# First sweep: plain fp32 matmuls for part of the tiles, remainders moved from Pool to Vector, and a new column order per row

A Trainium2 kernel in raw Bass, reviewed for correctness before it was run.

## The reference

~~~python
import numpy as np
import jax
import jax.numpy as jnp
def _softmax(x, axis=-1):
    return jax.nn.softmax(x, axis=axis)
def _gelu(x):
    return jax.nn.gelu(x, approximate=True)
def _silu(x):
    return jax.nn.silu(x)
def _sigmoid(x):
    return jax.nn.sigmoid(x)
def _layernorm(x, axis=-1, eps=1e-05):
    m = jnp.mean(x, axis=axis, keepdims=True)
    v = jnp.var(x, axis=axis, keepdims=True)
    return (x - m) / jnp.sqrt(v + eps)
def _scatter_add(tgt, idx, src, axis=0):
    return tgt.at[idx].add(src)
def _segment_sum(src, seg, n):
    return jax.ops.segment_sum(src, seg, n)
kernel_name = 'mk_adj_resnorm_d4_adj_r2_9172c1'
def setup_inputs(seed: int=0):
    np.random.seed(seed)
    _w = jnp.asarray
    def _rec_inputs():
        import jax
        import jax.numpy as jnp
        _gk = jax.random.key(seed)
        x = -0.000929 + 1 * jax.random.normal(jax.random.fold_in(_gk, 1), (4096, 128), jnp.float32)
        _w = (1.0 + jnp.arange(4096, dtype=jnp.float32)) ** (-0.5)
        _w = _w / _w.mean()
        _pij = jnp.clip(0.00390625 * _w[:, None] * _w[None, :], 0.0, 1.0)
        _a = jax.random.uniform(jax.random.fold_in(_gk, 2), (4096, 4096)) < _pij
        _a = jnp.logical_or(_a, jnp.eye(4096, dtype=bool))
        _af = _a.astype(jnp.float32)
        _af = _af * jax.random.uniform(jax.random.fold_in(_gk, 3), (4096, 4096), jnp.float32, 0.05, 1)
        adj = _af
        return (x, adj)
    x, adj = _rec_inputs()
    def _L0_gnn_setup():
        import jax, jax.numpy as jnp
        import numpy as np
        N = 4096
        F_IN = 128
        F_OUT = 128
        key = jax.random.key(seed)
        k1, k2, k3, k4, k5 = jax.random.split(key, 5)
        x = jax.random.normal(k1, (N, F_IN), dtype=jnp.float32)
        adj = jax.random.uniform(k2, (N, N), dtype=jnp.float32)
        kernel = jax.random.normal(k3, (F_IN, F_OUT), dtype=jnp.float32) * 0.05
        bias = jax.random.normal(k4, (F_OUT,), dtype=jnp.float32) * 0.05
        beta = jax.random.uniform(k5, (N,), dtype=jnp.float32)
        return {'x': x, 'adj': adj, 'kernel': kernel, 'bias': bias, 'beta': beta}
    _L0_gnn_all = _L0_gnn_setup()
    _L0_gnn_in = {k: v for k, v in _L0_gnn_all.items() if k in ('kernel', 'bias', 'beta')}
    del _L0_gnn_all
    def _L1_gnn_setup():
        import jax, jax.numpy as jnp
        import numpy as np
        N, D_IN, F1, F2, D_OUT = (5000, 128, 20, 20, 128)
        def _gcn(h, adj, W, b):
            return adj @ (h @ W) + b
        key = jax.random.key(seed)
        ks = jax.random.split(key, 8)
        x = jax.random.normal(ks[0], (N, D_IN), dtype=jnp.float32)
        adj = jax.random.uniform(ks[1], (N, N), dtype=jnp.float32)
        def glorot(k, fi, fo):
            s = 1.0 / np.sqrt(fi)
            return jax.random.uniform(k, (fi, fo), dtype=jnp.float32, minval=-s, maxval=s)
        W1 = glorot(ks[2], D_IN, F1)
        b1 = jnp.zeros((F1,), jnp.float32)
        W2 = glorot(ks[3], F1, F2)
        b2 = jnp.zeros((F2,), jnp.float32)
        W3 = glorot(ks[4], F2, D_OUT)
        b3 = jnp.zeros((D_OUT,), jnp.float32)
        return {'x': x, 'adj': adj, 'W1': W1, 'b1': b1, 'W2': W2, 'b2': b2, 'W3': W3, 'b3': b3}
    _L1_gnn_all = _L1_gnn_setup()
    _L1_gnn_in = {k: v for k, v in _L1_gnn_all.items() if k in ('W1', 'b1', 'W2', 'b2', 'W3', 'b3')}
    del _L1_gnn_all
    def _L2_gnn_setup():
        import jax, jax.numpy as jnp
        import numpy as np
        OVERFLOW_MARGIN = 1e-08
        N, D, OUT = (4096, 128, 128)
        key = jax.random.key(seed)
        k1, k2, k3 = jax.random.split(key, 3)
        values = jax.random.normal(k1, (N, D), dtype=jnp.float32)
        adjacency = jax.random.uniform(k2, (N, N), dtype=jnp.float32)
        W = jax.random.normal(k3, (D, OUT), dtype=jnp.float32) * 0.05
        b = jnp.zeros((OUT,), dtype=jnp.float32)
        return {'values': values, 'adjacency': adjacency, 'W': W, 'b': b}
    _L2_gnn_all = _L2_gnn_setup()
    _L2_gnn_in = {k: v for k, v in _L2_gnn_all.items() if k in ('W', 'b')}
    del _L2_gnn_all
    def _L3_gnn_setup():
        import jax, jax.numpy as jnp
        import numpy as np
        N = 4096
        D = 128
        def _xavier(key, shape):
            fan_in, fan_out = shape
            limit = float(np.sqrt(6.0 / (fan_in + fan_out)))
            return jax.random.uniform(key, shape, jnp.float32, -limit, limit)
        key = jax.random.key(seed)
        kH, kA, k1, k2, k3, k4 = jax.random.split(key, 6)
        return {'H': jax.random.normal(kH, (N, D), jnp.float32), 'adj': jax.random.uniform(kA, (N, N), jnp.float32), 'W_l': _xavier(k1, (D, D)), 'W_r': _xavier(k2, (D, D)), 'W_h': _xavier(k3, (D, D)), 'W_g': _xavier(k4, (D, D)), 'gamma': jnp.zeros((1,), jnp.float32)}
    _L3_gnn_all = _L3_gnn_setup()
    _L3_gnn_in = {k: v for k, v in _L3_gnn_all.items() if k in ('W_l', 'W_r', 'W_h', 'W_g', 'gamma')}
    del _L3_gnn_all
    return {'x': x, 'adj': adj, 'L0_gnn_kernel': _L0_gnn_in['kernel'], 'L0_gnn_bias': _L0_gnn_in['bias'], 'L0_gnn_beta': _L0_gnn_in['beta'], 'L1_gnn_W1': _L1_gnn_in['W1'], 'L1_gnn_b1': _L1_gnn_in['b1'], 'L1_gnn_W2': _L1_gnn_in['W2'], 'L1_gnn_b2': _L1_gnn_in['b2'], 'L1_gnn_W3': _L1_gnn_in['W3'], 'L1_gnn_b3': _L1_gnn_in['b3'], 'L2_gnn_W': _L2_gnn_in['W'], 'L2_gnn_b': _L2_gnn_in['b'], 'L3_gnn_W_l': _L3_gnn_in['W_l'], 'L3_gnn_W_r': _L3_gnn_in['W_r'], 'L3_gnn_W_h': _L3_gnn_in['W_h'], 'L3_gnn_W_g': _L3_gnn_in['W_g'], 'L3_gnn_gamma': _L3_gnn_in['gamma']}
def reference(x, adj, L0_gnn_kernel, L0_gnn_bias, L0_gnn_beta, L1_gnn_W1, L1_gnn_b1, L1_gnn_W2, L1_gnn_b2, L1_gnn_W3, L1_gnn_b3, L2_gnn_W, L2_gnn_b, L3_gnn_W_l, L3_gnn_W_r, L3_gnn_W_h, L3_gnn_W_g, L3_gnn_gamma):
    import jax
    import jax.numpy as jnp
    def _L0_gnn_ref(x, adj, kernel, bias, beta):
        import jax, jax.numpy as jnp
        import numpy as np
        N = 4096
        F_IN = 128
        F_OUT = 128
        inv_deg = 1.0 / (jnp.sum(adj, axis=1) + beta)
        agg = adj @ x + beta[:, None] * x
        out = inv_deg[:, None] * agg @ kernel + bias
        return out
    def _L1_gnn_ref(x, adj, W1, b1, W2, b2, W3, b3):
        import jax, jax.numpy as jnp
        import numpy as np
        N, D_IN, F1, F2, D_OUT = (5000, 128, 20, 20, 128)
        def _gcn(h, adj, W, b):
            return adj @ (h @ W) + b
        h = jax.nn.relu(_gcn(x, adj, W1, b1))
        h = jax.nn.relu(_gcn(h, adj, W2, b2))
        h = jax.nn.relu(_gcn(h, adj, W3, b3))
        return jax.nn.relu(h + x)
    def _L2_gnn_ref(values, adjacency, W, b):
        import jax, jax.numpy as jnp
        import numpy as np
        OVERFLOW_MARGIN = 1e-08
        N, D, OUT = (4096, 128, 128)
        fc_sc = values @ W + b
        d = jnp.sum(adjacency, axis=1)
        d_inv_sqrt = 1.0 / (jnp.sqrt(d) + OVERFLOW_MARGIN)
        laplacian = adjacency * d_inv_sqrt[:, None] * d_inv_sqrt[None, :]
        return laplacian @ fc_sc
    def _L3_gnn_ref(H, adj, W_l, W_r, W_h, W_g, gamma):
        import jax, jax.numpy as jnp
        import numpy as np
        N = 4096
        D = 128
        def _xavier(key, shape):
            fan_in, fan_out = shape
            limit = float(np.sqrt(6.0 / (fan_in + fan_out)))
            return jax.random.uniform(key, shape, jnp.float32, -limit, limit)
        H_l = H @ W_l
        H_r = H @ W_r
        S = H_l @ H_r.T
        beta = jax.nn.softmax(S, axis=-1)
        B = beta @ H
        O = B @ W_h @ W_g
        return adj @ H + gamma * O
    x = _layernorm(x + _L0_gnn_ref(x, adj, L0_gnn_kernel, L0_gnn_bias, L0_gnn_beta), axis=-1)
    x = _layernorm(x + _L1_gnn_ref(x, adj, L1_gnn_W1, L1_gnn_b1, L1_gnn_W2, L1_gnn_b2, L1_gnn_W3, L1_gnn_b3), axis=-1)
    x = _layernorm(x + _L2_gnn_ref(x, adj, L2_gnn_W, L2_gnn_b), axis=-1)
    x = _layernorm(x + _L3_gnn_ref(x, adj, L3_gnn_W_l, L3_gnn_W_r, L3_gnn_W_h, L3_gnn_W_g, L3_gnn_gamma), axis=-1)
    return x
_drawn_inputs = setup_inputs
def setup_inputs(seed=0):
    import zlib
    import numpy as np
    out = dict(_drawn_inputs(seed))
    spreads = {'L1_gnn_b1': (0.0, 0.1),
     'L1_gnn_b2': (0.0, 0.8),
     'L1_gnn_b3': (0.0, 0.8),
     'L2_gnn_b': (0.0, 0.1)}
    factors = {'L0_gnn_beta': 8.0}
    for name, (base, spread) in spreads.items():
        noise = np.random.default_rng([zlib.crc32(name.encode()), seed]).standard_normal(out[name].shape)
        drawn = base * np.exp(spread * noise) if base else spread * noise
        out[name] = jnp.asarray(drawn.astype(out[name].dtype))
    for name, factor in factors.items():
        out[name] = (out[name] * factor).astype(out[name].dtype)
    return out
~~~

## The kernel before

This version passed the check below.

Parts that the change does not touch are left out, as marked.

~~~python
from contextlib import ExitStack
import numpy as np
from collections import namedtuple
import concourse.bass as bass
from concourse import mybir
F32 = mybir.dt.float32
F32R = mybir.dt.float32r
ALU = mybir.AluOpType
ACT = mybir.ActivationFunctionType
AX_X = mybir.AxisListType.X
P = 128
N = 4096
D = 128
H = 20
HA = H + 1
NB = N // P
CB = 4
CW = CB * P
NC = NB // CB
GB = 2
NG = NB // GB
TW = GB * CW
NSWEEP = 6
NARROW = (1, 2, 3)
FLAT = (0, 1, 2, 3)
S4, S5 = 4, 5
RAW = 8
HL = 4
XP = 4
EPS = 1e-5
SQRT_GUARD = 1e-8
GQ = N // CW
KP = NB // 2
PW = 2 * CW
NT = GQ * KP
SUB_AT = 18
EXP_AT = 19
LAG = 21
RING = 22
SPLIT = tuple(range(1, KP, 2))
NSPLIT = len(SPLIT)
STAGES = {
# ... lines 43 to 50 left out
ORDER = (tuple(range(NC)), tuple(reversed(range(NC))), tuple(range(NC)), tuple(reversed(range(NC))))
AHEAD = (1, 2, 2)
LATE = (0, 1, 2, 3)
FILL = {4: (4, 5), 5: (5,)}
KEPT = tuple((c, c + 1) if c + 1 < NC else (c, c - 1) for c in range(NC))
Item = namedtuple("Item", "d h kept fused seq")
def row(s, r):
    return ORDER[s][r] if s in FLAT else r
def joined(s, c, d):
    return s < len(AHEAD) and used(s, c, d) and ORDER[s].index(c) - ORDER[s].index(d) >= AHEAD[s]
def used(s, c, d):
    return s == 0 or not joined(s - 1, c, d)
def held(s, c, d):
    return d in KEPT[c] and not (s == 0 and c in LATE)
def order_of(s, c):
    mine = [d for d in range(NC) if used(s, c, d) and not (s == 1 and d in FILL.get(c, ()))]
    if s == 0:
        last = [d for d in mine if c > 0 and d in KEPT[c] and d != c - 1] + [d for d in mine if d == c - 1]
    else:
        last = [d for d in (c + 1, c - 1, c) if d in mine and d in KEPT[c]]
        if s == 1:
            mine.reverse()
    mine = [d for d in mine if d not in last] + last
    newest = ORDER[s - 1][-1] if s > 0 else None
    if s > 0 and c in ORDER[s][:2]:
        mine = [d for d in mine if d != newest] + [d for d in mine if d == newest]
    if s in (1, 2) and c == ORDER[s][2]:
        mine = {1: [6, 7], 2: [1, 0, 3, 2]}[s]
    return mine
def plan():
    items, seq = {}, 0
    for s in FLAT:
        for r, c in enumerate(ORDER[s]):
            here = []
            for d in order_of(s, c):
                for h in range(CB // GB):
                    streamed = not held(s, c, d)
                    here.append(Item(d, h, not streamed, joined(s, c, d), seq if streamed else None))
                    seq += streamed
            items[s, r] = here
    return items, seq
ITEMS, T_WIDE = plan()
PLAIN = [[n for n, i in enumerate(ITEMS[0, c]) if not i.fused] for c in range(NC)]
POOL_LO = ((1, 2, 4, 6, 7, 9, 11, 12, 14), (0, 2, 3, 5, 7, 8, 10, 12, 13, 15), (0, 2, 4, 6, 8, 10, 11, 13, 15),
           (0, 2, 4, 6, 8, 10, 12, 14), (0, 2, 4, 6, 8, 10, 12, 14), (0, 3, 6, 9, 12, 15), (1, 5, 9, 13), (1, 5, 9, 13))
def first_counts():
    split, joint, at = {}, {}, 0
    for c in range(NC):
        for n, i in enumerate(ITEMS[0, c]):
            at += 1
            split[c, n] = at
            if i.fused and i.h == 1:
                at += 1
                joint[c, n - 1] = joint[c, n] = at
    return split, joint, at
SPLIT_AT, JOINT_AT, BASE_0 = first_counts()
T_FIRST = sum(not i.kept for c in range(NC) for i in ITEMS[0, c])
def sums_through(c, n):
    return sum(len(PLAIN[q]) - 1 for q in range(c)) + max(PLAIN[c].index(n), 1)
def lo_through(c, n):
    by_pool = n in POOL_LO[c]
    return by_pool, sum((m in POOL_LO[q]) == by_pool for q in range(c + 1) for m in range(NG) if (q, m) <= (c, n))
DVE_LO = sum(m not in POOL_LO[c] for c in range(NC) for m in range(NG))
STORES = [(s, r) for s in FLAT for r in range(NC) if any(i.fused for i in ITEMS[s, r])]
def row_end(s, r):
    return [(q, t) for q, t in sorted(ITEMS) if q == 0 or ITEMS[q, t][-1].kept].index((s, r)) + 1
def stored(s, c):
    return STORES.index((s, ORDER[s].index(c))) + 1 if (s, ORDER[s].index(c)) in STORES else 0
def same_bank(s, r):
    return max((n + 1 for n, (q, t) in enumerate(STORES) if (q, t) < (s, r) and t % 2 == r % 2), default=0)
def build(nc, adj_s, x_dram, beta_in, ident_in, comb_in, w, out):
    with ExitStack() as ctx:
        def sb(name, shape, dt=F32, on=ctx):
            return on.enter_context(nc.sbuf_tensor(name, shape, dt))
        def bank(name):
            return ctx.enter_context(nc.psum_tensor(name, [P, CW], F32))
# ... lines 127 to 216 left out
        acc01 = ctx.enter_context(nc.psum_tensor("acc01", [P, PW], F32))
        acc = [acc01[:, 0:CW], acc01[:, CW:PW]]
        rs01 = ctx.enter_context(nc.psum_tensor("rs01", [P, PW], F32))
        e0, e1 = bank("e0"), bank("e1")
        e23 = ctx.enter_context(nc.psum_tensor("e23", [P, PW], F32))
        e2, e3 = e23[:, 0:CW], e23[:, CW:PW]
        ahead = [rs01[:, 0:CW], rs01[:, CW:PW]]
        free_banks = (e0, e1)
        def sem(name):
            return ctx.enter_context(nc.semaphore(name))
        past_wait = sem("past_wait")
        first_in = sem("first_in")
        const_in, memset_done, out_done = sem("const_in"), sem("memset_done"), sem("out_done")
        x_in = [sem(f"x_in{i}") for i in range(XP)]
        raw_in = [sem(f"raw_in{i}") for i in range(RAW)]
        res_in = sem("res_in")
        x_hi_done, x_lo_done = sem("x_hi_done"), sem("x_lo_done")
        lo_pool_done = sem("lo_pool_done")
        sums_done = sem("sums_done")
        fill_mm, fill_done = sem("fill_mm"), sem("fill_done")
        hi_done, lo_done, pe_tile, pe_acc, sum_done = sem("hi_done"), sem("lo_done"), sem("pe_tile"), sem("pe_acc"), sem("sum_done")
        st_hi_done, st_lo_done = sem("st_hi_done"), sem("st_lo_done")
        st5_hi_done, st5_lo_done = sem("st5_hi_done"), sem("st5_lo_done")
        late_in = [sem(f"late_in{c}") for c in LATE]
        S = {k: sem(f"s_{k}") for k in STAGES}
        (wt_mm, wt_done, wt_mean, wt_scaled, wt_centred, qk_mm, qk_done, q_mm, q_hi_done,
         q_lo_done, k_hi_done, k_lo_done, v1_done, vh_done, vl_done, s_mm, s_copied, s_maxed,
         folded, mt_mm, m4_done, diag_done, row_mm, subbed, exped, ph_done, pl_done, pv_mm,
         bt_done, out_mm, lrec_done, lg_done, o1_done, o2_done, sa_done, ga_done, mva_done, fin_ve,
         fin_std, fin_rc, fin_nmr, fin_x, fin_xa, fin_xp, l_mm) = (sem(n) for n in (
# ... lines 247 to 257 left out
        def over_blocks(ap, n=CB):
            return ap.unsqueeze(1).broadcast_to([P, n, D])
        def chunks(eng, step):
            for s in range(NSWEEP):
                if s in FLAT:
# ... lines 263 to 267 left out
                with eng.Fori(0, (NC - 2) // 2) as i:
                    step(s, i * 2 + 2, 0)
                    step(s, i * 2 + 3, 1)
        def first(c):
            return isinstance(c, int) and c == 0
        def before(s, c):
            return (s - 1, NC - 1) if first(c) else (s, c - 1)
        def wide_no(s, c, g):
            return c * NG + ((s - S4) * NC * NG + g)
        def tile_no(s, c, g):
            return BASE_0 - T_FIRST + T_WIDE + wide_no(s, c, g)
        def hi_no(s, c, g):
            return NC * NG + wide_no(s, c, g)
        def lo_no(s, c, g):
            return DVE_LO + wide_no(s, c, g)
        def ring_through(seq):
            return BASE_0 - T_FIRST + seq + 1
        def group_no(s, c, g):
            return NG - 1 - g if s == S4 and first(c) else g
        def slot_no(s, c, g):
            return (T_WIDE + g) % RAW
        def landed(s, c, g):
            return c * (16 * NG // RAW) + 16 * ((T_WIDE + (s - S4) * NC * NG + g) // RAW + 1)
        def wait_slot(sp, s, c, g):
            if s == S4 and first(c) and g < RAW:
                sp.wait_ge(pe_tile, ring_through(T_WIDE - RAW + g))
            else:
                sp.wait_ge(lo_done, lo_no(s, c, g) - (RAW - 1))
        def wait_ring(sp, seq):
            t = seq - RAW
            if t < 0:
                return
            for c in range(NC):
                for n, i in enumerate(ITEMS[0, c]):
                    if i.seq == t:
                        wait_lo(sp, c, n)
                        if i.fused:
                            sp.wait_ge(pe_tile, JOINT_AT[c, n])
                        else:
                            sp.wait_ge(sum_done, sums_through(c, n))
                        return
            sp.wait_ge(pe_tile, ring_through(t))
        def wait_lo(eng, c, n):
            by_pool, count = lo_through(c, n)
            eng.wait_ge(lo_pool_done if by_pool else lo_done, count)
        def wait_row(eng, s, r):
            if s > 0 and not ITEMS[s, r][-1].kept:
                eng.wait_ge(pe_tile, ring_through(ITEMS[s, r][-1].seq))
            else:
                eng.wait_ge(pe_acc, row_end(s, r))
        def kept_tile(c, d, h):
            n = 2 * KEPT[c].index(d) + h
            region, base = {7: (kept_v, 0), 6: (kept_s, 0), 5: (kept_l, 0), 4: (kept_t, 0), 3: (kept_t, 4),
                            2: (kept_e, 0), 1: (kept_late, 0), 0: (kept_x, 0)}[c]
            return region[:, base + n, :]
        def tile_of(s, r, i):
            return kept_tile(row(s, r), i.d, i.h) if i.kept else raw[:, i.seq % RAW, :]
        def wait_tile(eng, s, r, i):
            c = row(s, r)
            if not i.kept:
                eng.wait_ge(raw_in[i.seq % RAW], 16 * (i.seq // RAW + 1))
            elif s == 0:
                eng.wait_ge(res_in, 64 * (c - len(LATE) + 1))
            elif s == 1 and c in LATE:
                eng.wait_ge(late_in[c], 64)
        def group(t, g):
            return t[:, g * GB * D:(g + 1) * GB * D]
# ... lines 335 to 354 left out
        TURNED = {r: [q for q in range(NC) if (q + 1 if q > 3 else q + 2) == r] for r in range(NC)}
        S4_PREPARED = {0: 2, 1: 1, 14: 0}
        LN_PARTS = ((0, 16), (16, 24), (24, NB))
        LN_SCALES = (NT - 34, NT - 4)
        POOL_LN = {NT - 53: (0, 3), NT - 51: (3, 6), NT - 49: (6, 9), NT - 47: (9, 12), NT - 45: (12, 14), NT - 43: (14, 16),
                   NT - 15: (16, 18), NT - 13: (18, 20), NT - 11: (20, 22), NT - 9: (22, 24)}
        LN_LAST = (NB - 2 * CB, NB - 3, NB)
        RESULT = ((0, 9, "fin_xp", 1), (9, 16, "fin_xp", 2), (16, 24, "fin_xp", 3), LN_LAST[:2] + ("fin_x", 1),
# ... lines 363 to 384 left out
        def h_blocks(s, c):
            if s == 2:
                return blocks(cols(h_b, c, CB * H))
            return blocks(cols(h_a, c, CB * HA))[:, :, 0:H]
        def alone(eng):
            eng.sem_inc(past_wait, 1)
        def wait_h(eng, s, d):
            eng.wait_ge(S["uw"], done("uw", s, ORDER[s].index(d)))
        block = ctx.enter_context(nc.Block())
        @block.sync
        def _(sp):
            def tile(c, g):
                return rows(adj_s, c * NG + g)
            def rows(t, n):
                return t[n] if isinstance(n, int) else t[bass.ds(n, 1)].rearrange("a p n -> (a p) n")
            def load_kept(c):
                if c > len(LATE):
                    sp.wait_ge(res_in, 64 * (c - len(LATE)))
                for d in KEPT[c]:
                    for h in range(2):
                        sp.dma_start(kept_tile(c, d, h), tile(c, 2 * d + h)).then_inc(res_in, 16)
            def load_late():
                sp.wait_ge(pe_acc, NC)
                for c in reversed(LATE):
                    for d in KEPT[c]:
                        for h in range(2):
                            sp.dma_start(kept_tile(c, d, h), tile(c, 2 * d + h)).then_inc(late_in[c], 16)
            def flat(s, r):
                c = row(s, r)
                if s == 0 and c not in LATE:
                    load_kept(c)
                for n, i in enumerate(ITEMS[s, r]):
                    g = 2 * i.d + i.h
                    if s == 0 and c == 0 and n % (NG // XP) == 0:
                        part_no = g * XP // NG
                        sp.dma_start(cols(x, part_no, NB * D // XP),
                                     cols(x_dram, part_no, NB * D // XP)).then_inc(x_in[part_no], 16)
                    if i.kept:
                        continue
                    if i.seq == first_of_1 + RAW:
                        load_late()
                    wait_ring(sp, i.seq)
                    sp.dma_start(raw[:, i.seq % RAW, :], tile(c, g)).then_inc(raw_in[i.seq % RAW], 16)
            first_of_1 = min(i.seq for r in range(NC) for i in ITEMS[1, r] if not i.kept)
            def step(s, c, par):
# ... lines 430 to 432 left out
                for g in range(NG):
                    wait_slot(sp, s, c, g)
                    k = slot_no(s, c, g)
                    sp.dma_start(raw[:, k, :], tile(c, group_no(s, c, g))).then_inc(raw_in[k], 16)
            chunks(sp, step)
            for a, b, by, count in RESULT:
                sp.wait_ge({"fin_x": fin_x, "fin_xa": fin_xa, "fin_xp": fin_xp}[by], count)
                sp.dma_start(out[:, a * D:b * D], v[:, a * D:b * D]).then_inc(out_done, 16)
            sp.wait_ge(out_done, 16 * len(RESULT))
        @block.gpsimd
        def _(pool):
            pool.wait_ge(first_in, 16 * len(consts_first))
            pool.wait_ge(x_in[0], 16)
            def keep_old_x(s, c):
                if s == 5:
                    if first(c):
                        pool.wait_ge(S["resid"], done("resid", 4, NC - 1))
                    else:
                        pool.wait_ge(S["xfin"], done("xfin", 5, c) - 1)
                        pool.wait_ge(S["mm1"], done("mm1", 5, c) - 1)
                    pool.wait_ge(S["xw"], done("xw", 4, NC - 1))
                else:
                    if not (s == 0 and first(c)):
                        pool.wait_ge(S["resid"], done("resid", s, c) - 1)
                        pool.wait_ge(S["xw"], done("xw", s, c) - 1)
                alone(pool)
                if s == 0 and first(c):
                    pool.wait_ge(const_in, n_const)
                if s == 0:
                    nc.gpsimd.tensor_tensor(blocks(xb[:, :]), blocks(cols(x, c)), over_blocks(bias0[:, :]),
                                            ALU.add).then_inc(S["xb"], 1)
                else:
                    nc.gpsimd.tensor_copy(xb[:, :], cols(x, row(s, c))).then_inc(S["xb"], 1)
            def stationary5_lo(d):
                pool.wait_ge(st5_hi_done, d + 1)
                nc.gpsimd.tensor_tensor(cols(st5_lo, d), cols(x, d), cols(st5_hi, d).bitcast(F32),
                                        ALU.subtract).then_inc(st5_lo_done, 1)
            def remainder(c, n):
                u = c * NG + n
                pool.wait_ge(hi_done, u + 1)
                nc.gpsimd.tensor_tensor(t_lo[:, u % HL, :], tile_of(0, c, ITEMS[0, c][n]),
                                        t0_hi[:, u % HL, :].bitcast(F32), ALU.subtract).then_inc(lo_pool_done, 1)
            def first_row(c):
                for n in range(NG):
                    if n == 1 and c > 0:
                        if c == 1:
                            for part in range(1, XP):
                                pool.wait_ge(x_in[part], 16)
                        keep_old_x(0, c - 1)
                    if n == 5:
                        if c > 0:
                            pool.wait_ge(pe_acc, c)
                            alone(pool)
                        nc.gpsimd.tensor_tensor(blocks(bx[:, :]), blocks(cols(x, c)), spread(cols(beta, c, CB)),
                                                ALU.mult).then_inc(S["bx"], 1)
                    if n == 13 and c > 0:
                        pool.wait_ge(S["norm"], done("norm", 0, c - 1))
                        alone(pool)
                        nc.gpsimd.tensor_copy(cols(x, c - 1), xn[:, :]).then_inc(S["xw"], 1)
                    if n in POOL_LO[c]:
                        remainder(c, n)
            def step(s, c, par):
                if s == 0:
                    first_row(c)
                    return
                ps, pc = before(s, c)
                if s == S4 and not (isinstance(c, int) and c < 2):
                    stationary5_lo(c - 2)
                if s == S5 and first(c):
                    stationary5_lo(NC - 2)
                if ps in STAGES["xb"]:
                    keep_old_x(ps, pc)
                if ps in STAGES["xw"]:
                    pool.wait_ge(S["norm"], done("norm", ps, pc))
                    alone(pool)
                    nc.gpsimd.tensor_copy(cols(x, row(ps, pc)), xn[:, :]).then_inc(S["xw"], 1)
                if s == S5 and first(c):
                    stationary5_lo(NC - 1)
            chunks(pool, step)
            keep_old_x(5, NC - 1)
            def keys_lo(c):
                pool.wait_ge(k_hi_done, c + 1)
                nc.gpsimd.tensor_tensor(cols(k_lo, c - 1), cols(v, c), cols(k_hi, c - 1).bitcast(F32),
                                        ALU.subtract).then_inc(k_lo_done, 1)
            def add_one(j):
                part = cols(x, j, 2 * CW)
# ... lines 519 to 521 left out
            def normalise_first(a, b):
                pool.wait_ge(fin_nmr, 1 if b <= LN_PARTS[0][1] else 2)
                for n in range(a, b):
                    i = nc.gpsimd.tensor_scalar(block_of(v, n), block_of(xf, n), rstd_a[:, n:n + 1],
# ... lines 526 to 528 left out
            def weights_lo(n):
                m = split_no(n)
                pool.wait_ge(ph_done, m + 1)
                nc.gpsimd.tensor_tensor(ring_lo[:, n % RING, :], slot(n), p_hi[:, m % 2, :].bitcast(F32),
                                        ALU.subtract).then_inc(pl_done, 1)
            pool.wait_ge(pe_tile, tile_no(S5, NC - 1, NG - 1) + 1)
            pool.wait_ge(S["xb"], done("xb", 5, NC - 1))
            for c in range(1, NC):
                keys_lo(c)
# ... lines 538 to 545 left out
        def _(act):
            def stationary_hi(d):
                act.wait_ge(S["vw"], done("vw", 3, ORDER[3].index(d)))
                nc.scalar.activation(cols(st_hi, d), cols(v, d), ACT.Copy).then_inc(st_hi_done, 1)
            def stationary5_hi(d):
                act.wait_ge(S["xw"], done("xw", 4, d))
                nc.scalar.activation(cols(st5_hi, d), cols(x, d), ACT.Copy).then_inc(st5_hi_done, 1)
            def evacuate(s, c, par):
                if s in NARROW:
# ... lines 555 to 557 left out
                else:
                    act.wait_ge(pe_tile, tile_no(s, c, NG - 1) + 1)
                if not (s == 0 and first(c)):
                    act.wait_ge(S["mm1"], done("mm1", s, c) - 1)
                nc.scalar.activation(at[:, :], acc[par][:, :], ACT.Copy).then_inc(S["at"], 1)
            def store_ahead(s, r):
                if (s, r) not in STORES:
                    return
                wait_row(act, s, r)
                if s > 0:
                    act.wait_ge(S["at"], done("at", s, r))
                nc.scalar.activation(sums[:, row(s, r), :], ahead[r % 2], ACT.Copy).then_inc(sums_done, 1)
            def second(s, c):
                if s == 0:
# ... lines 572 to 577 left out
                elif s == 5:
                    act.wait_ge(S["mm1"], done("mm1", s, c))
                    nc.scalar.activation(cols(v, c), e2[:, :], ACT.Copy).then_inc(S["ht"], 1)
            def deviation(s, c):
                if s in STAGES["std"]:
# ... lines 583 to 593 left out
            def transposed(s, c):
                if s in STAGES["xt"]:
                    act.wait_ge(S["tx"], done("tx", s, c))
                    if not (s == 0 and first(c)):
                        act.wait_ge(S["mu"], done("mu", s, c) - 1)
                    nc.scalar.activation(xt[:, :], e2[:, :], ACT.Copy).then_inc(S["xt"], 1)
            def next_h(s, c):
                if s in STAGES["uw"]:
                    if s == 0:
                        act.wait_ge(S["mu"], done("mu", s, c))
                    else:
                        act.wait_ge(S["mm2"], done("mm2", s, c))
                    nc.scalar.activation(h_blocks(s + 1, row(s, c)), blocks(e3[:, 0:CB * H]),
                                         ACT.Copy).then_inc(S["uw"], 1)
            def operand_hi(part):
                act.wait_ge(x_in[part], 16)
                nc.scalar.activation(cols(x_hi, part, NB * D // XP), cols(x, part, NB * D // XP),
                                     ACT.Copy).then_inc(x_hi_done, 1)
            def first_row(c):
                for n, i in enumerate(ITEMS[0, c]):
                    u = c * NG + n
                    if c == 0 and n % (NG // XP) == 0:
                        operand_hi(n * XP // NG)
                    wait_tile(act, 0, c, i)
                    if u >= HL:
                        act.wait_ge(pe_tile, SPLIT_AT[divmod(u - HL, NG)])
                    nc.scalar.activation(t0_hi[:, u % HL, :], tile_of(0, c, i), ACT.Copy).then_inc(hi_done, 1)
                    if c == 0:
                        if n == 4:
                            for dst, src in consts:
                                nc.scalar.dma_start(dst[:, :], src).then_inc(const_in, 16)
                        continue
                    if n == 2:
                        evacuate(0, c - 1, 1 - c % 2)
                        store_ahead(0, c - 1)
                    if n == 4:
                        second(0, c - 1)
                    if n == 8:
                        deviation(0, c - 1)
# ... lines 633 to 662 left out
            def step(s, c, par):
# ... lines 664 to 670 left out
                for g in range(NG):
# ... lines 672 to 679 left out
                    if not (s == S4 and first(c) and g < HL):
                        act.wait_ge(pe_tile, tile_no(s, c, g) - (HL - 1))
                    nc.scalar.activation(t_hi[:, g % HL, :], raw[:, k, :], ACT.Copy).then_inc(hi_done, 1)
                    if g == 2:
                        evacuate(ps, pc, 1 - par)
# ... lines 685 to 692 left out
                if s == 5 and first(c):
                    act.wait_ge(wt_mm, 1)
                    nc.scalar.activation(w_t[:, 0:3 * D], e1[:, 0:3 * D], ACT.Copy).then_inc(wt_done, 1)
                if s == 5 and isinstance(c, int) and c == 1:
                    act.wait_ge(qk_mm, 1)
                    nc.scalar.activation(w_qk[:, :], e1[:, 0:D], ACT.Copy)
                    nc.scalar.activation(w_hg[:, :], e1[:, D:2 * D], ACT.Copy).then_inc(qk_done, 1)
                    nc.scalar.activation(k0_hi[:, :], cols(v, 0), ACT.Copy).then_inc(k_hi_done, 1)
                    query_hi(0)
            def query_hi(i):
                act.wait_ge(q_mm, i + 1)
                nc.scalar.activation(q_hi[:, i % 2, :], query_bank(i)[:, :], ACT.Copy).then_inc(q_hi_done, 1)
            for dst, src in consts_first:
                nc.scalar.dma_start(dst[:, :], src).then_inc(first_in, 16)
            chunks(act, step)
            evacuate(5, NC - 1, 1)
            def keys_hi(c):
                if c == NC - 1:
                    act.wait_ge(S["ht"], done("ht", 5, c))
                nc.scalar.activation(cols(k_hi, c - 1), cols(v, c), ACT.Copy).then_inc(k_hi_done, 1)
            def values_hi(j):
                k = SPLIT[j]
                act.wait_ge(v1_done, 2 * k * D // (2 * CW) + 1)
                nc.scalar.activation(v_hi[:, j, :], x[:, 2 * k * D:2 * (k + 1) * D], ACT.Copy).then_inc(vh_done, 1)
            def exponent(n):
                act.wait_ge(subbed, n + 1)
                nc.scalar.activation(slot(n), slot(n), ACT.Exp).then_inc(exped, 1)
                if n % KP in SPLIT:
                    m = split_no(n)
                    act.wait_ge(exped, n + 1)
                    if m > 1:
                        act.wait_ge(pv_mm, split_pair(m - 2) + 1)
                    nc.scalar.activation(p_hi[:, m % 2, :], slot(n), ACT.Copy).then_inc(ph_done, 1)
            def copy_scores(t):
                act.wait_ge(s_mm, t + 1)
                if t >= RING:
                    act.wait_ge(pv_mm, t - RING + 1)
                nc.scalar.activation(slot(t), score_bank(t)[:, :], ACT.Copy).then_inc(s_copied, 1)
            def evacuate_weighted(i):
                act.wait_ge(pv_mm, (i + 1) * KP)
                if i > 0:
                    act.wait_ge(out_mm, i)
                nc.scalar.activation(bt[:, :], acc[i % 2][:, :], ACT.Copy).then_inc(bt_done, 1)
            def last_deviation(part):
                a, b = LN_PARTS[part]
# ... lines 738 to 766 left out
        def _(dve):
# ... lines 768 to 771 left out
            def row_sum(c, k):
# ... lines 773 to 775 left out
                if k == 1:
                    wait_tile(dve, 0, c, mine)
                    if c > 0:
                        dve.wait_ge(S["rr"], done("rr", 0, c) - 1)
                    nc.vector.tensor_tensor(rsum[:, :], tile_of(0, c, mine), tile_of(0, c, other),
                                            ALU.add).then_inc(sum_done, 1)
                    return
                dve.wait_ge(sum_done, sums_through(c, n) - 1)
                nc.vector.tensor_tensor(rsum[:, :], rsum[:, :], tile_of(0, c, other), ALU.add).then_inc(sum_done, 1)
            def fold(c):
                dve.wait_ge(sum_done, sums_through(c, PLAIN[c][-1]))
                if c > 0:
                    dve.wait_ge(S["mm1"], done("mm1", 0, c) - 1)
                nc.vector.tensor_tensor(row_folded, rsum[:, 0:CW], rsum[:, CW:2 * CW],
                                        ALU.add).then_inc(S["rr"], 1)
            def operand_lo(part):
                dve.wait_ge(x_hi_done, part + 1)
                nc.vector.tensor_tensor(cols(x_lo, part, NB * D // XP), cols(x, part, NB * D // XP),
                                        cols(x_hi, part, NB * D // XP).bitcast(F32), ALU.subtract).then_inc(x_lo_done, 1)
            def remainder(c, n):
                u = c * NG + n
                dve.wait_ge(hi_done, u + 1)
                nc.vector.tensor_tensor(t_lo[:, u % HL, :], tile_of(0, c, ITEMS[0, c][n]),
                                        t0_hi[:, u % HL, :].bitcast(F32), ALU.subtract).then_inc(lo_done, 1)
            def first_row(c):
                for n in range(NG):
                    if c == 0 and n % (NG // XP) == 0:
                        operand_lo(n * XP // NG)
                    if n not in POOL_LO[c]:
                        remainder(c, n)
                    if n in PLAIN[c][1:]:
                        row_sum(c, PLAIN[c].index(n))
                    if n == PLAIN[c][-1]:
                        fold(c)
                    if c > 0:
                        if n == 4:
                            residual_1(0, c - 1)
                        if n == 5:
                            residual_2(0, c - 1)
                        if n == 6:
                            statistics(0, c - 1)
                        if n == 8:
                            scales(0, c - 1)
            def stationary_lo(d):
                dve.wait_ge(st_hi_done, ORDER[3].index(d) + 1)
                nc.vector.tensor_tensor(cols(st_lo, d), cols(v, d), cols(st_hi, d).bitcast(F32),
                                        ALU.subtract).then_inc(st_lo_done, 1)
            def evacuate_narrow(s, r):
                if s not in NARROW:
# ... lines 825 to 828 left out
                if stored(s - 1, c) or s == 1 and c in FILL:
                    if s == 1 and c in FILL:
                        dve.wait_ge(fill_done, len(FILL))
                    else:
                        dve.wait_ge(sums_done, stored(s - 1, c))
# ... lines 834 to 929 left out
            def step(s, c, par):
# ... lines 931 to 938 left out
                for g in range(NG):
                    if s == S4 and first(c) and g in S4_PREPARED:
                        if S4_PREPARED[g] == 0:
                            laplacian_h(NC - 1)
                        stationary_lo(S4_PREPARED[g])
                    dve.wait_ge(hi_done, hi_no(s, c, g) + 1)
                    k = g % HL
                    nc.vector.tensor_tensor(t_lo[:, k, :], raw[:, slot_no(s, c, g), :],
# ... lines 947 to 1084 left out
        def _(pe):
# ... lines 1086 to 1167 left out
                    pe.wait_ge(S["xfin"], done("xfin", 5, NC - 1))
                if i > 2:
                    pe.wait_ge(o1_done, i - 2)
                mm(query_bank(i)[:, :], w_qk[:, :], cols(v, i), start=True, stop=True).then_inc(q_mm, 1)
            def first_sweep(c, par):
                a, f = acc[par], ahead[par]
                items = ITEMS[0, c]
                joint = [i.d for i in items if i.fused]
                if c > 1:
                    pe.wait_ge(S["at"], done("at", 0, c) - 2)
                for n, i in enumerate(items):
                    if c == 0:
                        pe.wait_ge(x_lo_done, i.d * XP // NC + 1)
                    hi, lo = t0_hi[:, n % HL, :], t_lo[:, n % HL, :]
                    pe.wait_ge(hi_done, c * NG + n + 1)
                    for j in range(GB):
                        b, m = i.d * CB + i.h * GB + j, slice(j * CW, (j + 1) * CW)
                        mm(a[:, :], block_of(x_hi, b), hi[:, m], start=(n == 0 and j == 0), stop=False)
                        mm(a[:, :], block_of(x_lo, b), hi[:, m], start=False, stop=False)
                    wait_lo(pe, c, n)
                    for j in range(GB):
                        b, m = i.d * CB + i.h * GB + j, slice(j * CW, (j + 1) * CW)
                        k = mm(a[:, :], block_of(x_hi, b), lo[:, m], start=False, stop=False)
                    k.then_inc(pe_tile, 1)
                    if i.fused and i.h == 1:
                        wait_h(pe, 0, i.d)
                        if i.d == joint[0] and same_bank(0, c):
                            pe.wait_ge(sums_done, same_bank(0, c))
                        for b in range(CB):
                            t = tile_of(0, c, items[n - 1 + b // GB])
                            k = mm(f[32 * b:32 * b + HA, :], cols(h_a, i.d * CB + b, HA),
                                   t[:, b % GB * CW:(b % GB + 1) * CW], start=(i.d == joint[0]),
                                   stop=(i.d == joint[-1]))
                        k.then_inc(pe_tile, 1)
                    if c > 0:
                        if n == 1:
# ... lines 1204 to 1208 left out
                if c == 0:
                    pe.wait_ge(first_in, 16 * len(consts_first))
                pe.wait_ge(S["bx"], done("bx", 0, c))
                for n in range(CB):
# ... lines 1213 to 1228 left out
            def opening(s):
# ... lines 1230 to 1232 left out
                if s == 1:
# ... lines 1234 to 1240 left out
                    epilogue_4(ps, pr)
                    pe.wait_ge(fill_done, len(FILL))
                else:
                    pe.wait_ge(S["at"], done("at", s, 0) - 2)
# ... lines 1245 to 1255 left out
            def products(s, r, n):
# ... lines 1257 to 1276 left out
                if not i.kept:
                    m.then_inc(pe_tile, 1)
                elif n == len(items) - 1:
                    m.then_inc(pe_acc, 1)
# ... lines 1281 to 1310 left out
            def wide_sweep(s, c, par):
# ... lines 1312 to 1316 left out
                for g in range(NG):
                    k, gg = g % HL, group_no(s, c, g)
                    hi, lo = t_hi[:, k, :], t_lo[:, k, :]
                    if first(c) and g % 2 == 0:
                        if s == S4:
                            pe.wait_ge(st_lo_done, ORDER[3].index(gg // 2) + 1)
                        else:
                            pe.wait_ge(st5_lo_done, gg // 2 + 1)
                    pe.wait_ge(hi_done, hi_no(s, c, g) + 1)
                    for j in range(GB):
                        b, m = gg * GB + j, slice(j * CW, (j + 1) * CW)
# ... lines 1328 to 1435 left out
INPUTS = ["beta", "L0_gnn_kernel", "L0_gnn_bias", "L1_gnn_W1", "L1_gnn_b1", "L1_gnn_W2", "L1_gnn_b2", "L1_gnn_b3",
          "L2_gnn_W", "L2_gnn_b", "L3_gnn_W_l", "L3_gnn_W_r", "L3_gnn_W_h", "L3_gnn_W_g",
          "L3_gnn_gamma"]
def kernel(**inputs):
# ... lines 1440 to 1456 left out
    aps = {k: nc.dram_tensor(f"in_{k}", a.shape, F32, kind="ExternalInput").ap() for k, a in arrays.items()}
    out = nc.dram_tensor("out", (P, NB * D), F32, kind="ExternalOutput").ap()
# ... lines 1459 to 1462 left out
~~~

## The change

The first sweep used to split every adjacency tile into a rounded high part and a remainder. Now only tiles that meet an already overwritten chunk of `x`, plus a few chosen by `PLAIN_SPLIT`, are split; the rest go straight to TensorE as fp32 against `x`. The Pool engine no longer computes remainders, so one counter `lo_done` over `SPLIT_LIST` replaces the pair of counters. `order_of` spreads the joint chunks through each row and puts chunks `c` and `c + 1` late among the plain ones.

~~~diff
--- before.py
+++ after.py
@@ -64,9 +64,14 @@
     return d in KEPT[c] and not (s == 0 and c in LATE)
 def order_of(s, c):
     mine = [d for d in range(NC) if used(s, c, d) and not (s == 1 and d in FILL.get(c, ()))]
     if s == 0:
-        last = [d for d in mine if c > 0 and d in KEPT[c] and d != c - 1] + [d for d in mine if d == c - 1]
+        joint, plain = list(range(c)), [d for d in mine if d > c + 1] + [d for d in (c, c + 1) if d < NC]
+        mine = []
+        while joint or plain:
+            ahead = len(mine) * c >= (c - len(joint) + 1) * NC - NC // 2
+            mine.append(joint.pop(0) if joint and (ahead or not plain) else plain.pop(0))
+        last = [d for d in mine if d == c - 1]
     else:
         last = [d for d in (c + 1, c - 1, c) if d in mine and d in KEPT[c]]
         if s == 1:
             mine.reverse()
@@ -90,10 +95,14 @@
             items[s, r] = here
     return items, seq
 ITEMS, T_WIDE = plan()
 PLAIN = [[n for n, i in enumerate(ITEMS[0, c]) if not i.fused] for c in range(NC)]
-POOL_LO = ((1, 2, 4, 6, 7, 9, 11, 12, 14), (0, 2, 3, 5, 7, 8, 10, 12, 13, 15), (0, 2, 4, 6, 8, 10, 11, 13, 15),
-           (0, 2, 4, 6, 8, 10, 12, 14), (0, 2, 4, 6, 8, 10, 12, 14), (0, 3, 6, 9, 12, 15), (1, 5, 9, 13), (1, 5, 9, 13))
+PLAIN_SPLIT = (0, 4, 5, 5, 5, 5, 4, 2)
+def split_tiles(c):
+    n, k = len(PLAIN[c]), PLAIN_SPLIT[c]
+    return [m for m in range(NG) if m not in PLAIN[c]] + [PLAIN[c][(2 * j + 1) * n // (2 * k)] for j in range(k)]
+SPLIT_0 = [sorted(split_tiles(c)) for c in range(NC)]
+SPLIT_LIST = [(c, n) for c in range(NC) for n in SPLIT_0[c]]
 def first_counts():
     split, joint, at = {}, {}, 0
     for c in range(NC):
         for n, i in enumerate(ITEMS[0, c]):
@@ -106,12 +115,10 @@
 SPLIT_AT, JOINT_AT, BASE_0 = first_counts()
 T_FIRST = sum(not i.kept for c in range(NC) for i in ITEMS[0, c])
 def sums_through(c, n):
     return sum(len(PLAIN[q]) - 1 for q in range(c)) + max(PLAIN[c].index(n), 1)
-def lo_through(c, n):
-    by_pool = n in POOL_LO[c]
-    return by_pool, sum((m in POOL_LO[q]) == by_pool for q in range(c + 1) for m in range(NG) if (q, m) <= (c, n))
-DVE_LO = sum(m not in POOL_LO[c] for c in range(NC) for m in range(NG))
+def split_no_0(c, n):
+    return SPLIT_LIST.index((c, n))
 STORES = [(s, r) for s in FLAT for r in range(NC) if any(i.fused for i in ITEMS[s, r])]
 def row_end(s, r):
     return [(q, t) for q, t in sorted(ITEMS) if q == 0 or ITEMS[q, t][-1].kept].index((s, r)) + 1
 def stored(s, c):
@@ -230,9 +237,8 @@
         x_in = [sem(f"x_in{i}") for i in range(XP)]
         raw_in = [sem(f"raw_in{i}") for i in range(RAW)]
         res_in = sem("res_in")
         x_hi_done, x_lo_done = sem("x_hi_done"), sem("x_lo_done")
-        lo_pool_done = sem("lo_pool_done")
         sums_done = sem("sums_done")
         fill_mm, fill_done = sem("fill_mm"), sem("fill_done")
         hi_done, lo_done, pe_tile, pe_acc, sum_done = sem("hi_done"), sem("lo_done"), sem("pe_tile"), sem("pe_acc"), sem("sum_done")
         st_hi_done, st_lo_done = sem("st_hi_done"), sem("st_lo_done")
@@ -276,11 +282,11 @@
             return c * NG + ((s - S4) * NC * NG + g)
         def tile_no(s, c, g):
             return BASE_0 - T_FIRST + T_WIDE + wide_no(s, c, g)
         def hi_no(s, c, g):
-            return NC * NG + wide_no(s, c, g)
+            return len(SPLIT_LIST) + wide_no(s, c, g)
         def lo_no(s, c, g):
-            return DVE_LO + wide_no(s, c, g)
+            return len(SPLIT_LIST) + wide_no(s, c, g)
         def ring_through(seq):
             return BASE_0 - T_FIRST + seq + 1
         def group_no(s, c, g):
             return NG - 1 - g if s == S4 and first(c) else g
@@ -299,18 +305,18 @@
                 return
             for c in range(NC):
                 for n, i in enumerate(ITEMS[0, c]):
                     if i.seq == t:
-                        wait_lo(sp, c, n)
                         if i.fused:
                             sp.wait_ge(pe_tile, JOINT_AT[c, n])
+                            return
+                        if (c, n) in SPLIT_LIST:
+                            sp.wait_ge(lo_done, split_no_0(c, n) + 1)
                         else:
-                            sp.wait_ge(sum_done, sums_through(c, n))
+                            sp.wait_ge(pe_tile, SPLIT_AT[c, n])
+                        sp.wait_ge(sum_done, sums_through(c, n))
                         return
             sp.wait_ge(pe_tile, ring_through(t))
-        def wait_lo(eng, c, n):
-            by_pool, count = lo_through(c, n)
-            eng.wait_ge(lo_pool_done if by_pool else lo_done, count)
         def wait_row(eng, s, r):
             if s > 0 and not ITEMS[s, r][-1].kept:
                 eng.wait_ge(pe_tile, ring_through(ITEMS[s, r][-1].seq))
             else:
@@ -466,13 +472,8 @@
             def stationary5_lo(d):
                 pool.wait_ge(st5_hi_done, d + 1)
                 nc.gpsimd.tensor_tensor(cols(st5_lo, d), cols(x, d), cols(st5_hi, d).bitcast(F32),
                                         ALU.subtract).then_inc(st5_lo_done, 1)
-            def remainder(c, n):
-                u = c * NG + n
-                pool.wait_ge(hi_done, u + 1)
-                nc.gpsimd.tensor_tensor(t_lo[:, u % HL, :], tile_of(0, c, ITEMS[0, c][n]),
-                                        t0_hi[:, u % HL, :].bitcast(F32), ALU.subtract).then_inc(lo_pool_done, 1)
             def first_row(c):
                 for n in range(NG):
                     if n == 1 and c > 0:
                         if c == 1:
@@ -488,10 +489,8 @@
                     if n == 13 and c > 0:
                         pool.wait_ge(S["norm"], done("norm", 0, c - 1))
                         alone(pool)
                         nc.gpsimd.tensor_copy(cols(x, c - 1), xn[:, :]).then_inc(S["xw"], 1)
-                    if n in POOL_LO[c]:
-                        remainder(c, n)
             def step(s, c, par):
                 if s == 0:
                     first_row(c)
                     return
@@ -610,15 +609,16 @@
                 nc.scalar.activation(cols(x_hi, part, NB * D // XP), cols(x, part, NB * D // XP),
                                      ACT.Copy).then_inc(x_hi_done, 1)
             def first_row(c):
                 for n, i in enumerate(ITEMS[0, c]):
-                    u = c * NG + n
                     if c == 0 and n % (NG // XP) == 0:
                         operand_hi(n * XP // NG)
-                    wait_tile(act, 0, c, i)
-                    if u >= HL:
-                        act.wait_ge(pe_tile, SPLIT_AT[divmod(u - HL, NG)])
-                    nc.scalar.activation(t0_hi[:, u % HL, :], tile_of(0, c, i), ACT.Copy).then_inc(hi_done, 1)
+                    if n in SPLIT_0[c]:
+                        u = split_no_0(c, n)
+                        wait_tile(act, 0, c, i)
+                        if u >= HL:
+                            act.wait_ge(pe_tile, SPLIT_AT[SPLIT_LIST[u - HL]])
+                        nc.scalar.activation(t0_hi[:, u % HL, :], tile_of(0, c, i), ACT.Copy).then_inc(hi_done, 1)
                     if c == 0:
                         if n == 4:
                             for dst, src in consts:
                                 nc.scalar.dma_start(dst[:, :], src).then_inc(const_in, 16)
@@ -792,17 +792,17 @@
                 dve.wait_ge(x_hi_done, part + 1)
                 nc.vector.tensor_tensor(cols(x_lo, part, NB * D // XP), cols(x, part, NB * D // XP),
                                         cols(x_hi, part, NB * D // XP).bitcast(F32), ALU.subtract).then_inc(x_lo_done, 1)
             def remainder(c, n):
-                u = c * NG + n
+                u = split_no_0(c, n)
                 dve.wait_ge(hi_done, u + 1)
                 nc.vector.tensor_tensor(t_lo[:, u % HL, :], tile_of(0, c, ITEMS[0, c][n]),
                                         t0_hi[:, u % HL, :].bitcast(F32), ALU.subtract).then_inc(lo_done, 1)
             def first_row(c):
                 for n in range(NG):
                     if c == 0 and n % (NG // XP) == 0:
                         operand_lo(n * XP // NG)
-                    if n not in POOL_LO[c]:
+                    if n in SPLIT_0[c]:
                         remainder(c, n)
                     if n in PLAIN[c][1:]:
                         row_sum(c, PLAIN[c].index(n))
                     if n == PLAIN[c][-1]:
@@ -1176,19 +1176,27 @@
                 if c > 1:
                     pe.wait_ge(S["at"], done("at", 0, c) - 2)
                 for n, i in enumerate(items):
                     if c == 0:
-                        pe.wait_ge(x_lo_done, i.d * XP // NC + 1)
-                    hi, lo = t0_hi[:, n % HL, :], t_lo[:, n % HL, :]
-                    pe.wait_ge(hi_done, c * NG + n + 1)
-                    for j in range(GB):
-                        b, m = i.d * CB + i.h * GB + j, slice(j * CW, (j + 1) * CW)
-                        mm(a[:, :], block_of(x_hi, b), hi[:, m], start=(n == 0 and j == 0), stop=False)
-                        mm(a[:, :], block_of(x_lo, b), hi[:, m], start=False, stop=False)
-                    wait_lo(pe, c, n)
-                    for j in range(GB):
-                        b, m = i.d * CB + i.h * GB + j, slice(j * CW, (j + 1) * CW)
-                        k = mm(a[:, :], block_of(x_hi, b), lo[:, m], start=False, stop=False)
+                        pe.wait_ge(x_in[i.d * XP // NC], 16)
+                    blocks_of = [(i.d * CB + i.h * GB + j, slice(j * CW, (j + 1) * CW)) for j in range(GB)]
+                    if n in SPLIT_0[c]:
+                        u = split_no_0(c, n)
+                        hi, lo = t0_hi[:, u % HL, :], t_lo[:, u % HL, :]
+                        if u == 0:
+                            pe.wait_ge(x_lo_done, XP)
+                        pe.wait_ge(hi_done, u + 1)
+                        for b, m in blocks_of:
+                            mm(a[:, :], block_of(x_hi, b), hi[:, m], start=(n == 0 and m.start == 0), stop=False)
+                            mm(a[:, :], block_of(x_lo, b), hi[:, m], start=False, stop=False)
+                        pe.wait_ge(lo_done, u + 1)
+                        for b, m in blocks_of:
+                            k = mm(a[:, :], block_of(x_hi, b), lo[:, m], start=False, stop=False)
+                    else:
+                        wait_tile(pe, 0, c, i)
+                        for b, m in blocks_of:
+                            k = mm(a[:, :], block_of(x, b), tile_of(0, c, i)[:, m],
+                                   start=(n == 0 and m.start == 0), stop=False)
                     k.then_inc(pe_tile, 1)
                     if i.fused and i.h == 1:
                         wait_h(pe, 0, i.d)
                         if i.d == joint[0] and same_bank(0, c):
~~~

## The check

The check is the build for the chip, then a run in the instruction-level simulator with its race detector on. The run must end, and the outputs must be finite and agree with the reference within bounds. The ways it can end:

A. it passes
B. a data race: two accesses to the same memory (SBUF, PSUM or DRAM) that nothing orders, a PSUM bank conflict among them
C. a semaphore race: a wait that different increments can meet, or an increment or clear that is not ordered with a wait and can change what the wait sees
D. deadlock or hang: instructions wait on each other for ever, whether the build finds the cycle, the simulator stops, or the run times out
E. NaN or inf turns up in an output or on the way
F. wrong values: finite, but they differ from the reference by more than the check allows
G. a read of memory that was never written or still holds another tile's data, or an access out of bounds
H. the build refuses the kernel: no space, an operand or instruction that the hardware rules do not allow, or a check of the builder such as low-precision accumulation
I. the chip stops the program with an error

## The review, before the run

**Row 0 start-up, the place that deserves the least trust.** For `s == 0, c == 0`, `joint` is empty and `plain` is `[2,3,4,5,6,7] + [0,1]`. `ahead` evaluates `0 >= 4`, which is false, and `last` is empty. Row 0 therefore runs d = 2,3,4,5,6,7,0,1, where the old order was 0 to 7.

SP loads the quarters of `x` by `part_no = g * XP // NG` at n = 0, 4, 8, 12. With the new order g is 4, 8, 12, 0, so the parts arrive as 1, 2, 3, 0. Part 0 is issued only at n = 12.

The consumers still count by position. ScalarE calls `operand_hi(n * XP // NG)`, so its first call is `operand_hi(0)`, which does `act.wait_ge(x_in[part], 16)` on part 0. VectorE calls `operand_lo(0)` at n = 0 and waits `x_hi_done >= 1`. PE was adapted: `pe.wait_ge(x_in[i.d * XP // NC], 16)` follows d.

Can SP reach n = 12? Row 0 is in `LATE`, so all 16 tiles are streamed with seq 0 to 15 over `RAW = 8` slots. Seq 0 to 7 need no wait. At n = 8, `wait_ring(sp, 8)` gives t = 0, which is tile (0, 0).
- The tile is not fused, and `PLAIN_SPLIT[0] = 0` keeps it out of `SPLIT_LIST`.
- SP first waits `pe_tile >= SPLIT_AT[0, 0] = 1`. Of the loads, PE needs only `x_in[1]` and `raw_in[0]`, so this is met.
- SP then waits `sum_done >= sums_through(0, 0) = max(0, 1) = 1`.

The first increment of `sum_done` is `row_sum(0, 1)`, which VectorE issues at n = 1, behind `operand_lo(0)` in its own stream. The cycle closes:
- SP at n = 8 waits for VectorE's first row sum.
- VectorE waits for `x_hi_done`.
- ScalarE waits for `x_in[0]`.
- The DMA for `x_in[0]` sits in SP's stream at n = 12.

The Trainium skill's "Trainium Architecture — The Big Picture" says each engine has its own instruction stream and meets the others only through semaphores, so nothing lets SP pass its wait. Pool is also parked on `pool.wait_ge(x_in[0], 16)`. No visible line loads part 0 elsewhere. The old order issued part 0 at n = 0, so the cycle is new.

**Overwritten `x`.** Pool writes `cols(x, c - 1)` during row c. Plain matmuls now read `block_of(x, b)`. Every fused item (d < c) is in `SPLIT_0[c]`, so plain reads have d >= c. The write follows `S["norm"]` of row c - 1, after that row's matmuls. Safe.

**Ring release.** A fused tile is released by `JOINT_AT`, which PE reaches only after `lo_done`. A plain split tile is released by `lo_done` plus `sum_done`, and an unsplit one by `SPLIT_AT` plus `sum_done`. Every reader is covered.

**`t0_hi` and `t_lo` slots.** Both are indexed by `u % HL`. ScalarE waits `SPLIT_AT[SPLIT_LIST[u - HL]]`, and VectorE follows `hi_done`. Safe.

**Counts.** There are 56 fused tiles and 30 chosen ones, so `SPLIT_LIST` has 86 entries. `hi_no` and `lo_no` both start from that length, and each split tile increments each counter once. The indices in `split_tiles` stay in range and distinct (row 7: n = 2, k = 2 gives 0 and 1).

**PSUM and start flags.** The first matmul of a row has `start` on either branch (`n == 0 and m.start == 0`). Bank use is unchanged.

**Numerics and dtypes.** `x` and the raw tiles enter the subtractions without a bitcast, as fp32, so an unsplit product should be no less accurate than the three-term split.

**Before the stall.** Loads and the first row-0 matmuls run, each of these matmuls behind `x_in` and `raw_in`. No race or stray read is visible there.

Chances: A 2%, B 1%, C 1%, D 93%, E 0%, F 1%, G 1%, H 1%, I 0%.

Forecast: D.

## The result

The version deadlocked.

~~~text
DeadlockException: Deadlock detected!
simulate(): machine quiescent with 17 timeline(s) still parked — deadlock:
  core 0 I-1475: parked on SemWait { wait: SyncWait { sync_type: semaphore, id: 105, ant_name: Some("x_in0"), wait_mode: sem_ge_imm, wait_value: Some(16), wait_reg: None }, receive_overhead_ns: 35 }
  core 0 I-1478: parked on DeviceAcquire { device: Engine { engine: Pool, component: WAIT_STAGE }, role: OTHER, parts: DeviceParts { mask: 65535, mode: 0 } }
  core 0 I-1927: parked on SemWait { wait: SyncWait { sync_type: semaphore, id: 105, ant_name: Some("x_in0"), wait_mode: sem_ge_imm, wait_value: Some(16), wait_reg: None }, receive_overhead_ns: 8 }
  core 0 I-1929: parked on DeviceAcquire { device: Engine { engine: Activation, component: WAIT_STAGE }, role: OTHER, parts: DeviceParts { mask: 65535, mode: 0 } }
  core 0 I-1930: parked on DeviceAcquire { device: Engine { engine: Activation, component: WAIT_STAGE }, role: OTHER, parts: DeviceParts { mask: 65535, mode: 0 } }
  core 0 I-4163: parked on SemWait { wait: SyncWait { sync_type: semaphore, id: 118, ant_name: Some("x_hi_done"), wait_mode: sem_ge_imm, wait_value: Some(1), wait_reg: None }, receive_overhead_ns: 7 }
  core 0 I-4165: parked on DeviceAcquire { device: Engine { engine: DVE, component: WAIT_STAGE }, role: OTHER, parts: DeviceParts { mask: 65535, mode: 0 } }
  core 0 I-6562: parked on DeviceAcquire { device: Engine { engine: PE, component: WAIT_STAGE }, role: OTHER, parts: DeviceParts { mask: 65535, mode: 0 } }
  core 0 I-6562: parked on SemWait { wait: SyncWait { sync_type: semaphore, id: 109, ant_name: Some("raw_in0"), wait_mode: sem_ge_imm, wait_value: Some(32), wait_reg: None }, receive_overhead_ns: 29 }
  core 0 I-6563: parked on DeviceAcquire { device: Engine { engine: PE, component: WAIT_STAGE }, role: OTHER, parts: DeviceParts { mask: 65535, mode: 0 } }
  core 0 I-6565: parked on DeviceAcquire { device: Engine { engine: PE, component: WAIT_STAGE }, role: OTHER, parts: DeviceParts { mask: 65535, mode: 0 } }
  core 0 I-65: parked on SemWait { wait: SyncWait { sync_type: semaphore, id: 127, ant_name: Some("sum_done"), wait_mode: sem_ge_imm, wait_value: Some(1), wait_reg: None }, receive_overhead_ns: 0 }
  Core 0: DVE waits for ACT, ACT waits for SP, SP waits for DVE.
  The program has branches, so an instruction said to be still to come may never run.
  Core 0: DVE is stuck at I-4163 (TensorTensor, kernel.py:793): x_hi_done (Sem118) is 0 and must be >= 1. ACT I-1927 (Activation, kernel.py:609) would add 1, but ACT is stuck at it; 3 more instructions would add to it.
[cut]
~~~

## The repair

A later version passed the same check. Against the failing version:

~~~diff
--- before.py
+++ after.py
@@ -58,25 +58,27 @@
     return ORDER[s][r] if s in FLAT else r
 def joined(s, c, d):
     return s < len(AHEAD) and used(s, c, d) and ORDER[s].index(c) - ORDER[s].index(d) >= AHEAD[s]
 def used(s, c, d):
     return s == 0 or not joined(s - 1, c, d)
 def held(s, c, d):
     return d in KEPT[c] and not (s == 0 and c in LATE)
 def order_of(s, c):
     mine = [d for d in range(NC) if used(s, c, d) and not (s == 1 and d in FILL.get(c, ()))]
+    if s == 0 and c == 0:
+        return mine
     if s == 0:
         joint, plain = list(range(c)), [d for d in mine if d > c + 1] + [d for d in (c, c + 1) if d < NC]
         mine = []
         while joint or plain:
-            ahead = len(mine) * c >= (c - len(joint) + 1) * NC - NC // 2
-            mine.append(joint.pop(0) if joint and (ahead or not plain) else plain.pop(0))
-        last = [d for d in mine if d == c - 1]
+            due = len(mine) * c >= (c - len(joint) + 1) * NC - NC // 2
+            mine.append(joint.pop(0) if joint and (due or not plain) else plain.pop(0))
+        last = [c - 1]
     else:
         last = [d for d in (c + 1, c - 1, c) if d in mine and d in KEPT[c]]
         if s == 1:
             mine.reverse()
     mine = [d for d in mine if d not in last] + last
     newest = ORDER[s - 1][-1] if s > 0 else None
     if s > 0 and c in ORDER[s][:2]:
         mine = [d for d in mine if d != newest] + [d for d in mine if d == newest]
     if s in (1, 2) and c == ORDER[s][2]:
~~~

## Which parts matter

Each of these was run through the same check:

- only the part of the repair at lines 67 to 67 (from `if s == 0:`) of the failing version: passed the check
- only the part of the repair at lines 71 to 73 (from `ahead = len(mine) * c >= (c - len(joint) + 1) * NC - NC // 2`) of the failing version: was refused by the build ("ValueError: tuple.index(x): x not in tuple /   line 97, in <module>: ITEMS, T_WIDE = plan() /   line 93, in plan: here.append(Item(d, h, not streamed, joined(s, c, d), seq if streamed else None))")

## Why

The fault lies in the new order of row 0, set against code that loads the quarters of `x` by item and still converts them by position.

For `s == 0, c == 0`, `joint` is empty and `plain` is `[2, 3, 4, 5, 6, 7]` followed by `[0, 1]`. The test for `ahead` is 0 >= 4, so the loop pops `plain` in that order, and `last` is empty. Row 0 runs d = 2, 3, 4, 5, 6, 7, 0, 1.

SP derives the quarter of `x` from the item: `part_no = g * XP // NG`, with `NG = 16` and `XP = 4`. At n = 0, 4, 8 and 12 the value of g is 4, 8, 12 and 0, so SP issues parts 1, 2, 3 and 0. ScalarE and VectorE derive it from the position: `operand_hi(n * XP // NG)` and `operand_lo(n * XP // NG)` both begin with part 0.

The places in code order are these:
- SP: `wait_ring(sp, i.seq)` at n = 8 comes before the DMA for part 0 at n = 12.
- ScalarE: `operand_hi(0)` at n = 0 is its first step of the row, and it waits `x_in[0]`.
- VectorE: `operand_lo(0)` at n = 0 comes before `row_sum(0, 1)` at n = 1.

At n = 8 the sequence number is 8, so `wait_ring` looks for t = 0, which is tile (0, 0). That tile is neither fused nor split. SP therefore waits `pe_tile` for 1, which PE can give, and then `sum_done` for `sums_through(0, 0)` = max(0, 1) = 1.

The tool shows the same places. I-65 is parked on `sum_done` with wait value 1. DVE is stuck at line 793 with `x_hi_done` at 0, and ACT at line 609 on `x_in0`. The summary is "DVE waits for ACT, ACT waits for SP, SP waits for DVE."

PE is parked on `raw_in0` for 32, which is 16 * (8 // 8 + 1), the tile of seq 8. It needed only parts 1 and 2 for its first eight tiles. PE and Pool, the latter also on `x_in0`, are held up by the cycle and are not part of it.

The repair that counts is `if s == 0 and c == 0:` with `return mine`. For row 0, `mine` is 0 to 7, so parts go out as 0, 1, 2, 3 at n = 0, 4, 8, 12. Part 0 is then issued before SP's first ring wait, and position and item name the same part again. The run with only this piece passed, so it is the cure: the wait stays and its producer becomes reachable.

The other piece does nothing for the fault. `due` is a rename of `ahead`. `last = [c - 1]` equals the old list for c > 0. For c = 0 it would be `[-1]`, and `ORDER[s].index(-1)` inside `joined` fails. That agrees with the `tuple.index(x): x not in tuple` refusal when this piece was run alone, so as written it needs the early return before it.

The repair leaves the two conventions for naming a part in place; they merely agree in row 0 again. Making `operand_hi` and `operand_lo` follow the item instead is not run. The tool output is cut, and some lines of `row_sum` are left out. Neither touches the cycle, but what else stands in the cut text is not known.

## On a chip

It would very probably hang on a chip as well: the three engines' own instruction streams wait on semaphores that, in the code shown, only the next one in the cycle, or a DMA it issues, raises. This rests on the code and on the Trainium skill's "Debugging Trainium Hangs", which lists an unsatisfiable set of semaphore waits among the usual causes of a kernel-level hang; no chip run is shown.

## The review in hindsight

The review was right, and the tool's cycle is the one it wrote out. The deciding step was computing row 0's order by hand and setting SP's item-based index beside the position-based one: "The consumers still count by position."

It then asked "Can SP reach n = 12?" and evaluated `wait_ring(sp, 8)` down to `sum_done` for 1. That was needed, because loading part 0 late does not deadlock by itself. It deadlocks because SP has a wait in front of that load whose producer stands behind the same part. Following VectorE's stream to see `operand_lo(0)` ahead of `row_sum(0, 1)` closed the cycle.

It also kept PE out of the cycle, since of the loads PE's first tile needs only `x_in[1]` and `raw_in[0]`. The tool agrees: PE is parked on the slot for seq 8. Its later checks found nothing else, and the passing run of the one-piece repair gives no sign that they missed anything.

## What to carry to other kernels

When the order of a loop's items changes, list every engine that derives an index from the loop position and every one that derives it from the item, and check that they still name the same piece of data. Then walk the loading engine's stream wait by wait and see, at each, whether each load needed to satisfy that wait has been issued by then; here the first wait, on `pe_tile`, could be met and the next, on `sum_done`, could not. The first trip deserves its own evaluation with real numbers, because empty lists and zero factors there can give an order that no later row has.
